# A change to a kernel

A Trainium2 kernel in raw Bass. Each change is traced through the code before it is run; then its result is given, and at the end why.

## The inputs

The reference program's inputs, by name, type and shape:

~~~text
L0_attn_x: float32 [4, 512, 512]
L0_attn_wq: float32 [2048, 512]
L0_attn_wk: float32 [512, 512]
L0_attn_wv: float32 [512, 512]
L0_attn_wo: float32 [512, 2048]
L0_attn_q_norm_w: float32 [2048]
L0_attn_k_norm_w: float32 [512]
L0_ffn_gate_w: float32 [1408, 512]
L0_ffn_up_w: float32 [1408, 512]
L0_ffn_down_w: float32 [512, 1408]
L0_ffn_gate_s: float32 [1408]
L0_ffn_up_s: float32 [1408]
L0_ffn_down_s: float32 [512]
~~~

## The kernel

This version passes the check below. Parts that the changes do not touch are left out, as marked.

~~~python
from contextlib import ExitStack
import concourse.bass as bass
import numpy as np
from concourse import mybir
F32 = mybir.dt.float32
F32R = mybir.dt.float32r
F16 = mybir.dt.float16
ACT = mybir.ActivationFunctionType
ALU = mybir.AluOpType
P = 128
B, T, D = 4, 512, 512
H, G, HD = 32, 8, 64
REP = H // G
WINDOW = 256
INTER = 1408
KC = D // P
TT = T // P
QC, KVC = H * HD // P, G * HD // P
WQKV = (H + 2 * G) * HD
NB = WINDOW // P + 1
WIN = NB * P
IC = INTER // P
RMS_EPS, LN_EPS = 1e-6, 1e-5
BIG = 1e30
VSCALE = 1024.0
NGEMM = QC + KVC + TT
NSQ = QC + KVC - 2
TAIL_BANKS = (6, 0)
Z_BANKS = (1, 2, 3, 5)
QK_RING = 4
LATE = 3
ROOT_AT, LATE_INVERSE_AT = (QC + 2, QC + KVC + 1), 4
WBLOCKS = WQKV // T
WEIGHTS_DUE = (1, 5, 9, 13, QC + 2)
UNITS = 2 * TT * REP
LAG = TT + 1
STEP = 6
START = 4
STATS_AT, NORM_AT = 3, 5
LAGS = {"split": 3, "scores": 0, "transpose": 2, "exps": 0, "weigh": 4, "take": 5, "invert_sums": 6}
COUPLE_LAGS = {**LAGS, "take": 6, "invert_sums": 7}
OF_FOUR_HEADS = ("take", "invert_sums")
DRAIN = max(COUPLE_LAGS.values())
RING = 4
PIECE = 3
DMA = 16
RATIO = 2.0 ** (-8.0 / H)
TINY = 1e-30
V_COLS = 2 * HD + 2
O_COLS = HD + 1
CONSTANTS = 6
LOW_BITS = 0xFFFF
PARTS = 3
BITS_AT = (19, 20, 21)
S1_END, S2_END = 50244, 45212
def projection_schedule():
    order, norms, late = [], iter(range(LATE)), iter(range(LATE, QC + KVC))
    for n in range(NGEMM):
        if n in ROOT_AT:
            order += [("root", ROOT_AT.index(n)), ("inverse" if n == ROOT_AT[0] else "last inverse", ROOT_AT.index(n))]
        order.append(("gemm", n))
        order += [("late norm", f) for _, f in zip(range(1), late)]
        if n == LATE_INVERSE_AT:
            order.append(("late inverse", 1))
        if NGEMM - LATE <= n + 1 < NGEMM:
            order += [("norm", f) for _, f in zip(range(1), norms)]
    return order
def feed_forward_pieces():
    return [(kind, c, min(PIECE, IC - c)) for c in range(0, IC, PIECE) for kind in ("gate", "up", "down")]
SCHEDULE = projection_schedule()
PIECES = feed_forward_pieces()
Z_AT = (7, 8)
def feed_forward_slots():
    slots = []
    for m in range(B):
        for c in range(IC):
            slots.append(("chunk", m, c))
            if m < B - 1 and c in Z_AT:
                slots.append(("z", m + 1, Z_AT.index(c)))
    return slots
LATE_UNITS = (2, 4, 18, 20)
LATE_NORMS = {}
for _k, _f in enumerate(range(LATE, QC + KVC)):
    LATE_NORMS[_k // len(LATE_UNITS), LATE_UNITS[_k % len(LATE_UNITS)]] = _f
def late_norms(n, first, end):
    return [LATE_NORMS[n, u] for u in LATE_UNITS if first <= u < end and (n, u) in LATE_NORMS]
SLOTS = feed_forward_slots()
def due(n, u):
    for stage, lag in (LAGS if n < LAG else COUPLE_LAGS).items():
        nn, uu = divmod(UNITS * n + u - lag, UNITS)
        if 0 <= nn < B * TT and (stage not in OF_FOUR_HEADS or uu % REP == REP - 1):
            yield stage, nn, uu
def at_least(eng, sem, value):
    if isinstance(value, int) and value <= 0:
        return
    eng.wait_ge(sem, value)
def part_products(a_hi, a_lo, b_hi, b_lo):
    return ((a_hi, b_hi), (a_lo, b_hi), (a_hi, b_lo))
def window(i):
    first = max(0, i - NB + 1)
    return first, i - first + 1, (first - i + NB - 1) * P
def qk_stores(b, f):
    return DMA * ((QC + KVC) // QK_RING * b + f // QK_RING)
def sandwich_layer(nc, x, wqT, wkT, wvT, woT, q_norm, k_norm, gateT, upT, downT, gate_s, up_s, down_s, out):
    x_t = x.rearrange("b (i p) d -> b p i d", p=P)
    out_t = out.rearrange("b (i p) d -> b p i d", p=P)
    x_flat = x.rearrange("b (i p) d -> (b i) p d", p=P)
    q_scr = nc.dram_tensor("q_scr", [B * H, HD, 2, T], F32, kind="Internal").ap()
    k_scr = nc.dram_tensor("k_scr", [B * G, HD, 2, T], F32, kind="Internal").ap()
    v_scr = nc.dram_tensor("v_scr", [B * G, P, TT, V_COLS], F16, kind="Internal").ap()
    o_scr = nc.dram_tensor("o_scr", [B * TT, TT, P, 2 * REP * HD], F32, kind="Internal").ap()
    vn_scr = nc.dram_tensor("vn_scr", [P, G * HD], F32, kind="Internal").ap()
    z_scr = nc.dram_tensor("z_scr", [B * TT, P, D], F32, kind="Internal").ap()
    with ExitStack() as ctx:
        def sb(scope, name, shape, dt=F32):
            return scope.enter_context(nc.sbuf_tensor(name, shape, dt))
        def sem(name):
            return ctx.enter_context(nc.semaphore(name))
        def sems(names):
            return [sem(name) for name in names.split()]
        bank = [ctx.enter_context(nc.psum_tensor(f"bank{i}", [P, 512], F32)) for i in range(8)]
# ... lines 122 to 144 left out
            qn_raw = sb(s1, "qn_raw", [P, QC])
            norm_w = sb(s1, "norm_w", [P, QC + KVC])
            with ExitStack() as before_norms:
                w_stage = sb(before_norms, "w_stage", [P, 2, KC, T])
            qk = sb(s1, "qk", [P, QK_RING, 2, T], F32R)
        with ExitStack() as s2:
            q_st = sb(s2, "q_st", [P, 2, REP, T], F32R)
            k_st = sb(s2, "k_st", [P, 2, 2, T], F32R)
            v_st = sb(s2, "v_st", [P, 2, TT, V_COLS], F16)
            bias1, _ = [sb(s2, name, [P, REP, WIN]) for name in ("bias1", "spare4")]
            v_norm = sb(s2, "v_norm", [P, G + 2, HD])
            u_sb = sb(s2, "u_sb", [P, RING, WIN])
            low = sb(s2, "low", [P, RING])
            p_sb = sb(s2, "p_sb", [P, RING, WIN])
            pT_hi = sb(s2, "pT_hi", [P, RING, WIN], F16)
            pT_lo = sb(s2, "pT_lo", [P, RING, WIN], F16)
            inv_sum = sb(s2, "inv_sum", [P, 2, REP])
            sb(s2, "spare", [P, REP * HD])
            o_raw = sb(s2, "o_raw", [P, 2, REP, O_COLS])
            o_mid = sb(s2, "o_mid", [P, REP, HD])
            o_out = sb(s2, "o_out", [P, TT, REP, HD])
            f_bits = sb(s2, "f_bits", [P, PARTS, D])
            used_bits = sb(s2, "used_bits", [P, D])
# ... lines 168 to 210 left out
        v_ones = sem("v_ones")
        qk_stored, v_stored = sems("qk_stored0 qk_stored1 qk_stored2 qk_stored3"), sem("v_stored")
        held = sem("held")
        heads_loaded, v_loaded, o_stored, wo_loaded = sems("heads_loaded0 heads_loaded1"), sems("v_loaded0 v_loaded1"), sems("o_stored0 o_stored1 o_stored2 o_stored3"), sem("wo_loaded")
        dist_ready, bias_ready, vn_loaded = sems("dist_ready bias_ready vn_loaded")
        s_psum, u_ready, p_ready, pT_psum, pT_hi_ready, pT_ready, pv_done = sems(
            "s_psum u_ready p_ready pT_psum pT_hi_ready pT_ready pv_done")
        inv_sum_ready, o_raw_ready, o_mid_ready, o_ready = sems(
            "inv_sum_ready o_raw_ready o_mid_ready o_ready")
        tile_loaded = sems("tile_loaded0 tile_loaded1")
        wo_hi_ready, wo_ready, res1_loaded, oT_psum, oT_hi_ready, oT_ready, oT_used = sems(
            "wo_hi_ready wo_ready res1_loaded oT_psum oT_hi_ready oT_ready oT_used")
        y_stats, y_moments, y_var, y_rstd, y_normed, z_ready, z_stored = sems(
            "y_stats y_moments y_var y_rstd y_normed z_ready z_stored")
        bits_loaded, bits_ready, bits_masked, lo_counted, lo_summed = sems(
            "bits_loaded bits_ready bits_masked lo_counted lo_summed")
        f_loaded = sems("f_loaded0 f_loaded1")
        f_hi_ready, f_ready, scales_loaded, z_loaded, z_stats, z_moments, z_var, z_rstd, z_normed = sems(
            "f_hi_ready f_ready scales_loaded z_loaded z_stats z_moments z_var z_rstd z_normed")
        zT_psum, zT_hi_ready, zT_ready, gu_psum, silu_ready, hid_ready, h_hi_ready, h_ready = sems(
            "zT_psum zT_hi_ready zT_ready gu_psum silu_ready hid_ready h_hi_ready h_ready")
        down_done, ys_ready, f_stats, f_moments, f_var, f_rstd, f_normed, f_sum, last_sum, res_loaded, out_stored = sems(
            "down_done ys_ready f_stats f_moments f_var f_rstd f_normed f_sum last_sum res_loaded out_stored")
        def piece(j):
            kind, at, size = PIECES[j]
            if kind == "down":
                src = f_stage[:, j % 2, 0:size * D].rearrange("p (c d) -> p c d", c=size)
                return (src, *(dn[at // PIECE][:, part] for part in range(2)))
            src = f_stage[:, j % 2, 0:KC * P * size].rearrange("p (k n) -> p k n", k=KC)
            g = ("gate", "up").index(kind)
            return (src, *(gu[at // PIECE][:, part, :, g] for part in range(2)))
        def hidden(m, c):
            if m < B - 1:
                return [h[:, (IC * m + c) % 2].rearrange("p (i t) -> p i t", i=TT) for h in (h_hi, h_lo)]
            cols = slice(P * (c % PIECE), P * (c % PIECE) + P)
            return [gu[c // PIECE][:, part, :, 0, cols] for part in range(2)]
        block = ctx.enter_context(nc.Block())
        def hold(eng):
            eng.sem_inc(held, 1)
        @block.sync
        def _(sp):
            w_src = [wqT[:, T * j:T * j + T] for j in range(H * HD // T)] + [wkT, wvT]
            def load_weights(j):
                at_least(sp, w_ready, j - 1)
                sp.dma_start(w_stage[:, j % 2], w_src[j].rearrange("(k p) n -> p k n", p=P)).then_inc(w_loaded[j % 2], DMA)
# ... lines 256 to 286 left out
            def store_qk(b, f):
                sp.wait_ge(qk_ready, (QC + KVC) * b + f + 1)
                scr, head = (q_scr, b * H + 2 * f) if f < QC else (k_scr, b * G + 2 * (f - QC))
                sp.dma_start(scr[bass.ds(head, 2)].rearrange("h d t n -> (h d) t n"),
                             qk[:, f % QK_RING].bitcast(F32)).then_inc(qk_stored[f % QK_RING], DMA)
            def stage1_stored(batches):
                for s in range(QK_RING):
                    sp.wait_ge(qk_stored[s], qk_stores(batches, 0))
                sp.wait_ge(v_stored, DMA * batches)
            def load_heads(n, s):
                at_least(sp, s_psum, UNITS * (n - 1) + UNITS // 2 * (s + 1))
                g = 2 * n + s
                for copy in range(2):
                    sp.dma_start(k_st[copy:P:2, s].bitcast(F32), k_scr[g]).then_inc(heads_loaded[s], DMA)
                sp.dma_start(q_st[:, s].bitcast(F32),
                             q_scr[g * REP:g * REP + REP].rearrange("h d t n -> (d t) h n")).then_inc(heads_loaded[s], DMA)
            def load_values(n, s):
                at_least(sp, pv_done, UNITS * (n - 1) + UNITS // 2 * (s + 1))
                sp.dma_start(v_st[:, s], v_scr[2 * n + s]).then_inc(v_loaded[s], DMA)
# ... lines 306 to 309 left out
            def store_o(n, s, i):
                sp.wait_ge(o_ready, 2 * TT * n + TT * s + i + 1)
                sp.dma_start(o_scr[n, i, :, s * REP * HD:(s + 1) * REP * HD],
                             o_out[:, i].rearrange("p r d -> p (r d)")).then_inc(o_stored[i], DMA)
            def load_o(t):
                b, i = divmod(t, TT)
                at_least(sp, oT_psum, 4 * (t - 1))
                sp.wait_ge(o_stored[i], DMA * 2 * TT * (b + 1))
                hold(sp)
                sp.dma_start(o_in[:, t % 2], o_scr[b * TT:b * TT + TT, i].rearrange("g p c -> p g c")).then_inc(tile_loaded[t % 2], DMA)
            def load_residual(t):
                at_least(sp, z_ready, t)
                sp.dma_start(x_res[:], x_flat[t]).then_inc(res1_loaded, DMA)
            def store_z(t):
                sp.wait_ge(z_ready, t + 1)
                sp.dma_start(z_scr[t], z_out[:]).then_inc(z_stored, DMA)
            def load_wo(group):
                at_least(sp, wo_ready, TT * group)
                hold(sp)
                sp.dma_start(wo_stage[:], woT.rearrange("(g c p) d -> g p c d", g=QC // TT, p=P)[bass.ds(group, 1)]
                             .rearrange("a p c d -> p (a c) d")).then_inc(wo_loaded, DMA)
            def load_bits(t):
                at_least(sp, bits_ready, PARTS * t)
                hold(sp)
                for part, w in enumerate((gateT, upT, downT)):
                    flat = w.rearrange("(p a) n -> p (a n)", p=P).rearrange("p (k c) -> k p c", c=D)
                    sp.dma_start(f_bits[:, part], flat[bass.ds(t, 1)].rearrange("a p c -> p (a c)")).then_inc(bits_loaded, DMA)
            def store_late(n, first, end):
                for f in late_norms(n, first, end):
                    store_qk(B - 1, f)
                    if f == QC + KVC - 1:
                        stage1_stored(B)
            def attend(n):
                tile = n - LAG
                if n:
                    load_heads(n, 1)
                    store_o(n - 1, 1, 2)
                    load_values(n, 1)
                    store_o(n - 1, 1, 3)
                    if tile < 0:
                        load_wo(n - 1)
                    else:
                        load_bits(tile)
                store_late(n, 0, UNITS // 2)
                store_o(n, 0, 0)
                if tile > 0:
                    store_z(tile - 1)
                if tile >= 0:
                    load_residual(tile)
                store_o(n, 0, 1)
                if n + 1 < B * TT:
                    load_heads(n + 1, 0)
                store_o(n, 0, 2)
                if n + 1 < B * TT:
                    load_values(n + 1, 0)
                if tile + 1 >= 0:
                    load_o(tile + 1)
                store_o(n, 0, 3)
                store_late(n, UNITS // 2, UNITS)
                for i in range(TT // 2):
                    store_o(n, 1, i)
            sp.wait_ge(gemm_done, NGEMM * B)
            sp.dma_start(v_norm[:, 0:G].rearrange("p g d -> p (g d)"), vn_scr).then_inc(vn_loaded, DMA)
            sp.dma_start(v_norm[:, G:G + 2].rearrange("p g d -> p (g d)"), vn_scr[:, 0:2 * HD]).then_inc(vn_loaded, DMA)
            for n in range(B * TT):
                attend(n)
            for i in range(TT // 2, TT):
                store_o(B * TT - 1, 1, i)
            def load_z(tile, m, done):
                sp.dma_start(tile[:], z_scr[bass.ds(TT * m, TT)].rearrange("i p d -> p i d")).then_inc(done, DMA)
            def load_piece(j):
                kind, at, size = PIECES[j]
                at_least(sp, f_ready, j - 1)
                if kind == "down":
                    src = downT[P * at:P * (at + size), :].rearrange("(c p) d -> p c d", p=P)
                    dst = f_stage[:, j % 2, 0:size * D].rearrange("p (c d) -> p c d", c=size)
                else:
                    src = (gateT if kind == "gate" else upT)[:, P * at:P * (at + size)].rearrange("(k p) n -> p k n", p=P)
                    dst = f_stage[:, j % 2, 0:KC * P * size].rearrange("p (k n) -> p k n", k=KC)
                sp.dma_start(dst, src).then_inc(f_loaded[j % 2], DMA)
            load_o(B * TT - TT)
            for i in range(TT):
                sp.wait_ge(o_stored[i], DMA * 2 * B * TT)
            sp.wait_ge(z_stored, DMA * (B * TT - LAG - 1))
            sp.wait_ge(lo_counted, 1)
            load_z(z_in, 0, z_loaded)
# ... lines 396 to 409 left out
            store_z(B * TT - 1)
            sp.wait_ge(z_stored, DMA * B * TT)
            sp.wait_ge(z_normed, TT)
            load_z(z_in, 1, z_loaded)
            for j in range(TT + 1, len(PIECES)):
                load_piece(j)
            def store_out(m):
                sp.wait_ge(f_sum, TT * m + TT)
                sp.dma_start(out_t[m], y_s[:]).then_inc(out_stored, DMA)
# ... lines 419 to 431 left out
        def _(pool):
# ... lines 433 to 438 left out
            nc.gpsimd.affine_select(out=ident[:], in_=ident[:], compare_op=ALU.not_equal, fill=1.0, base=0,
                                    pattern=[[-1, P]], channel_multiplier=1).then_inc(const_ready, 1)
            def inverse_root(count, var_ready, value, done):
                pool.wait_ge(var_ready, value)
                nc.gpsimd.tensor_tensor(out=rstd[:, 0:count], in0=var_eps[:, 0:count], in1=minus_half[:, 0:count],
                                        op=ALU.pow).then_inc(done, 1)
# ... lines 445 to 452 left out
            nc.gpsimd.affine_select(out=dist[:], in_=dist[:], compare_op=ALU.is_ge, fill=BIG, base=WINDOW,
                                    pattern=[[-1, WIN]], channel_multiplier=1).then_inc(dist_ready, 1)
            pool.wait_ge(dist_ready, 2 + H + 4 * REP)
            nc.gpsimd.affine_select(out=dist[:], in_=dist[:], compare_op=ALU.is_ge, fill=BIG, base=0,
                                    pattern=[[1, WIN]], channel_multiplier=-1).then_inc(dist_ready, 1)
            pool.wait_ge(dist_ready, 3 + H + 4 * REP)
            def make_bias(n, s):
                at_least(pool, u_ready, UNITS * (n - 1) + UNITS // 2 * (s + 1))
                hold(pool)
                nc.gpsimd.tensor_tensor(out=bias[s][:], in0=dist[:].unsqueeze(1).broadcast_to([P, REP, WIN]),
                                        in1=slopes[:, 2 * REP * (n % TT) + REP * s:2 * REP * (n % TT) + REP * s + REP].unsqueeze(2).broadcast_to([P, REP, WIN]),
                                        op=ALU.mult).then_inc(bias_ready, 1)
# ... lines 465 to 477 left out
            def split_wo(group, i):
                chunk = bass.ds(TT * group + i, 1)
                pool.wait_ge(wo_loaded, DMA * (group + 1))
                hold(pool)
                nc.gpsimd.tensor_copy(wo_hi[:, chunk], wo_stage[:, i:i + 1]).then_inc(wo_hi_ready, 1)
                pool.wait_ge(wo_hi_ready, TT * group + i + 1)
                hold(pool)
                nc.gpsimd.tensor_tensor(out=wo_lo[:, chunk], in0=wo_stage[:, i:i + 1], in1=wo_hi[:, chunk].bitcast(F32),
                                        op=ALU.subtract).then_inc(wo_ready, 1)
            def split_late(n, first, end):
                for f in late_norms(n, first, end):
                    pool.wait_ge(qk_hi_ready, (QC + KVC) * (B - 1) + f + 1)
                    pool.wait_ge(qk_ready, (QC + KVC) * (B - 1) + f)
                    nc.gpsimd.tensor_tensor(out=qk[:, f % QK_RING, 1], in0=raw[:, f], in1=qk[:, f % QK_RING, 0].bitcast(F32),
                                            op=ALU.subtract).then_inc(qk_ready, 1)
            def add_residual(t):
                pool.wait_ge(y_normed, t + 1)
                pool.wait_ge(res1_loaded, DMA * (t + 1))
                at_least(pool, z_stored, DMA * t)
                nc.gpsimd.tensor_tensor(out=z_out[:], in0=y_n[:], in1=x_res[:], op=ALU.add).then_inc(z_ready, 1)
            def attend(n):
                tile = n - LAG
# ... lines 500 to 539 left out
            def add_z(m, i):
                pool.wait_ge(f_normed, TT * m + i + 1)
                nc.gpsimd.tensor_tensor(out=y_s[:, i], in0=y_s[:, i], in1=z_in[:, i], op=ALU.add).then_inc(f_sum, 1)
# ... lines 543 to 554 left out
        def _(act):
            act.wait_ge(const_ready, CONSTANTS)
            nc.scalar.activation(warm[:], ones[:, 0:1], ACT.Sqrt)
            def round_xT(b):
                for kc in range(KC):
                    act.wait_ge(xT_psum, KC * b + kc + 1)
                    if kc < KC - 1:
                        at_least(act, xT_used, (KC - 1) * (b - 1) + kc + 1)
                    else:
                        at_least(act, gemm_done, NGEMM * b)
                    nc.scalar.activation(xT_hi[:, kc], bank[4 + kc][:], ACT.Copy).then_inc(xT_hi_ready, 1)
            def norm(b, f):
                if f:
                    round_raw(b, f - 1)
                if f == QC + KVC - 1:
                    round_raw(b, f)
            def round_weights(j):
                act.wait_ge(w_loaded[j % 2], DMA * (j // 2 + 1))
                if j == WBLOCKS - 1:
                    act.wait_ge(v_scaled, 1)
                nc.scalar.activation(w_hi[:, j], w_stage[:, j % 2], ACT.Copy).then_inc(w_hi_ready, 1)
            def square_v():
                act.wait_ge(w_loaded[1], DMA * WBLOCKS // 2)
                for kc in range(KC):
                    nc.scalar.activation(raw[:, QC + kc], w_stage[:, 1, kc], ACT.Square).then_inc(v_squared, 1)
            def norm_of_v():
                act.wait_ge(v_norm_psum, 1)
                nc.scalar.activation(raw[:, QC + KVC - 1], bank[7][:], ACT.Sqrt, scale=VSCALE ** -2,
                                     bias=eps_tiny[:]).then_inc(v_norm_ready, 1)
            def round_raw(b, f):
                act.wait_ge(scaled, (QC + KVC) * b + f + 1)
                at_least(act, qk_stored[f % QK_RING], qk_stores(b, f))
                nc.scalar.activation(qk[:, f % QK_RING, 0], raw[:, f], ACT.Copy).then_inc(qk_hi_ready, 1)
            def project(b, last=False):
                first = isinstance(b, int) and b == 0
                for kind, n in SCHEDULE:
# ... lines 591 to 601 left out
                    elif kind == "gemm" and n < QC + KVC:
# ... lines 603 to 612 left out
                        at_least(act, qk_ready, (QC + KVC) * (b - 1) + n + 1)
                        nc.scalar.activation(raw[:, n], bank[n % 4][:], ACT.Copy).then_inc(raw_ready, 1)
                        if n in (0, QC):
                            at_least(act, ssq_psum, 2 * (b - 1) + n // QC + 1)
# ... lines 617 to 622 left out
                    elif kind == "gemm":
# ... lines 624 to 628 left out
                        nc.scalar.activation(v_out[:, :, i, HD:2 * HD], bank[n % 4][:].rearrange("p (g d) -> p g d", g=G),
                                             ACT.Copy).then_inc(v_hi_ready, 1)
            round_weights(0)
            round_xT(0)
# ... lines 633 to 637 left out
            def exps(n, u):
                A, i, r = UNITS * n + u, u // REP % TT, u % REP
                a, w = 2 * TT * n + u // REP, P * window(i)[1]
                act.wait_ge(u_ready, A + 1)
                at_least(act, pT_psum, A - RING + 1)
                nc.scalar.activation(p_sb[:, u % RING, 0:w], u_sb[:, u % RING, 0:w], ACT.Exp, scale=-1.0,
                                     bias=low[:, u % RING:u % RING + 1]).then_inc(p_ready, 1)
            def round_pT(n, u):
                A, w = UNITS * n + u, P * window(u // REP % TT)[1]
                act.wait_ge(pT_psum, A + 1)
                at_least(act, pv_done, A - RING + 1)
                nc.scalar.activation(pT_hi[:, u % RING, 0:w], bank[2 + u % 2][:, 0:w], ACT.Copy).then_inc(pT_hi_ready, 1)
            def take_values(n, u):
                a = 2 * TT * n + u // REP
                act.wait_ge(pv_done, UNITS * n + u + 1)
                at_least(act, o_mid_ready, a - 1)
                nc.scalar.activation(o_raw[:, u // REP % 2].rearrange("p r d -> p (r d)"),
                                     bank[4 + u // REP % 2][:, 0:REP * O_COLS], ACT.Copy).then_inc(o_raw_ready, 1)
            def round_oT(t, m, banks=(6,)):
                act.wait_ge(oT_psum, 4 * t + m + 1)
                at_least(act, oT_used, 4 * t + m - 1)
                nc.scalar.activation(oT_hi[:, m % 2].rearrange("p c n -> p (c n)"), bank[banks[m % len(banks)]][:], ACT.Copy).then_inc(oT_hi_ready, 1)
            def unit_work(n, u):
                for stage, nn, uu in due(n, u):
                    work = {"transpose": round_pT, "exps": exps, "take": take_values}.get(stage)
                    if work:
                        work(nn, uu)
            for n in range(B * TT):
                tile = n - LAG
                for u in range(UNITS):
                    unit_work(n, u)
                    if n == 0 and u == 0:
                        round_raw(B - 1, LATE - 1)
                    for f in late_norms(n, u - 1, u):
                        round_raw(B - 1, f)
                    m, at = divmod(u - START - 1, STEP)
                    if tile >= 0 and m in range(4) and at == 0:
                        round_oT(tile, m)
            for u in range(UNITS, UNITS + DRAIN):
                unit_work(B * TT - 1, u)
                if u == UNITS + 1:
                    round_oT(B * TT - LAG, 0, TAIL_BANKS)
            def finish_tile(t):
                for m in range(1, 4):
                    round_oT(t, m, TAIL_BANKS)
                if t + 1 < B * TT:
                    round_oT(t + 1, 0, TAIL_BANKS)
            def round_zT(m, banks, chunks):
                for kc, at in zip(chunks, banks):
                    act.wait_ge(zT_psum, KC * m + kc + 1)
                    nc.scalar.activation(zT_hi[m % 2][:, kc], bank[at][:], ACT.Copy).then_inc(zT_hi_ready, 1)
            def round_piece(j):
                src, hi, _ = piece(j)
                act.wait_ge(f_loaded[j % 2], DMA * (j // 2 + 1))
                nc.scalar.activation(hi, src, ACT.Copy).then_inc(f_hi_ready, 1)
            for k in range(LAG):
                finish_tile(B * TT - LAG + k)
# ... lines 695 to 700 left out
            for slot, (kind, m, c) in enumerate(SLOTS):
# ... lines 702 to 707 left out
                C = IC * m + c
# ... lines 709 to 712 left out
                if m < B - 1:
                    at_least(act, down_done, C - 1)
                nc.scalar.activation(hidden(m, c)[0], hid[:].rearrange("p (i t) -> p i t", i=TT), ACT.Copy).then_inc(h_hi_ready, 1)
                if m == 0 and c + 3 < len(PIECES):
                    if c == 0:
                        act.wait_ge(oT_used, 4 * B * TT)
                    if c == 2 * PIECE:
                        act.wait_ge(z_stored, DMA * B * TT)
                    round_piece(c + 3)
        @block.vector
        def _(dve):
            def layer_stats(k, loaded, value, tiles, stats_ready, moments_ready, var_ready):
                count = len(tiles)
                dve.wait_ge(loaded, value)
                for i, tile in enumerate(tiles):
                    nc.vector.bn_stats(stats[:, i], tile).then_inc(stats_ready, 1)
                for i in range(count):
                    dve.wait_ge(stats_ready, count * k + i + 1)
                    hold(dve)
                    nc.vector.bn_aggr(moments[:, i], stats[:, i]).then_inc(moments_ready, 1)
                dve.wait_ge(moments_ready, count * k + count)
                nc.vector.tensor_scalar_add(var_eps[:, 0:count], moments[:, 0:count, 1], LN_EPS).then_inc(var_ready, 1)
            def first_stats():
                for i in range(TT):
                    dve.wait_ge(tile_in[i], DMA)
                    nc.vector.bn_stats(stats[:, i], x_in[:, i]).then_inc(ln_stats, 1)
                    if i:
                        dve.wait_ge(ln_stats, i)
                        nc.vector.bn_aggr(moments[:, i - 1], stats[:, i - 1]).then_inc(ln_moments, 1)
                dve.wait_ge(ln_stats, TT)
                nc.vector.bn_aggr(moments[:, TT - 1], stats[:, TT - 1]).then_inc(ln_moments, 1)
                dve.wait_ge(ln_moments, TT)
                nc.vector.tensor_scalar_add(var_eps[:], moments[:, :, 1], LN_EPS).then_inc(ln_var, 1)
            def layer_norm(k, dst, src, i, rstd_ready, normed):
                dve.wait_ge(rstd_ready, k + 1)
                nc.vector.tensor_scalar(dst, src, moments[:, i, 0:1], rstd[:, i:i + 1], ALU.subtract, ALU.mult).then_inc(normed, 1)
            def stats_x(b):
                layer_stats(b, x_loaded, DMA * b, [x_in[:, i] for i in range(TT)], ln_stats, ln_moments, ln_var)
            def norm_x(b):
                for i in range(TT):
                    layer_norm(b, x_in[:, i], x_in[:, i], i, ln_rstd, ln_done)
            def split_xT(b):
                for kc in range(KC):
                    dve.wait_ge(xT_hi_ready, KC * b + kc + 1)
                    nc.vector.tensor_tensor(xT_lo[:, kc], bank[4 + kc][:], xT_hi[:, kc].bitcast(F32), ALU.subtract).then_inc(xT_ready, 1)
            def split_weights(j):
                dve.wait_ge(w_hi_ready, j + 1)
                nc.vector.tensor_tensor(w_lo[:, j], w_stage[:, j % 2], w_hi[:, j].bitcast(F32), ALU.subtract).then_inc(w_ready, 1)
            def scale_v():
                dve.wait_ge(w_loaded[1], DMA * WBLOCKS // 2)
                dve.wait_ge(v_norm_ready, 1)
                nc.vector.reciprocal(inv_rms[:, 1], raw[:, QC + KVC - 1]).then_inc(v_inv_ready, 1)
                dve.wait_ge(v_inv_ready, 1)
                nc.vector.tensor_tensor(w_stage[:, 1], w_stage[:, 1], inv_rms[:, 1:2].broadcast_to([P, KC, T]), ALU.mult).then_inc(v_scaled, 1)
            def split_raw(b, f):
                dve.wait_ge(qk_hi_ready, (QC + KVC) * b + f + 1)
                nc.vector.tensor_tensor(qk[:, f % QK_RING, 1], raw[:, f], qk[:, f % QK_RING, 0].bitcast(F32), ALU.subtract).then_inc(qk_ready, 1)
            def scale_raw(b, f):
                dve.wait_ge(inv_ready, 2 * b + f // QC + 1)
                nc.vector.scalar_tensor_tensor(raw[:, f], raw[:, f], norm_w[:, f:f + 1], inv_rms[:, f // QC],
                                               ALU.mult, ALU.mult).then_inc(scaled, 1)
            def inverse(b, n):
                dve.wait_ge(root_ready, 2 * b + n + 1)
                nc.vector.reciprocal(inv_rms[:, n], inv_rms[:, n]).then_inc(inv_ready, 1)
            def norm(b, f):
                scale_raw(b, f)
                if f:
                    split_raw(b, f - 1)
                if f == QC + KVC - 1:
                    split_raw(b, f)
# ... lines 783 to 828 left out
            def add_bias(n, u):
                A, i = UNITS * n + u, u // REP % TT
                _, tiles, at = window(i)
                w = P * tiles
                if u % (UNITS // 2) == 0:
                    dve.wait_ge(bias_ready, 2 * n + 2 * u // UNITS + 1)
                dve.wait_ge(s_psum, A + 1)
                at_least(dve, p_ready, A - RING + 1)
                hold(dve)
                nc.vector.tensor_tensor_reduce(out=u_sb[:, u % RING, 0:w], in0=bank[u % 2][:, 0:w],
                                               in1=bias[2 * u // UNITS][:, u % REP, at:at + w], scale=1.0, scalar=BIG,
                                               op0=ALU.add, op1=ALU.min, accum_out=low[:, u % RING:u % RING + 1]).then_inc(u_ready, 1)
            def split_pT(n, u):
                w = P * window(u // REP % TT)[1]
                dve.wait_ge(pT_hi_ready, UNITS * n + u + 1)
                nc.vector.tensor_tensor(pT_lo[:, u % RING, 0:w], bank[2 + u % 2][:, 0:w], pT_hi[:, u % RING, 0:w],
                                        ALU.subtract).then_inc(pT_ready, 1)
            def invert_sums(n, u):
                a = 2 * TT * n + u // REP
                dve.wait_ge(o_raw_ready, a + 1)
                at_least(dve, o_mid_ready, a - 1)
                nc.vector.reciprocal(inv_sum[:, u // REP % 2], o_raw[:, u // REP % 2, :, HD]).then_inc(inv_sum_ready, 1)
            def split_oT(t, m, banks=(6,)):
                dve.wait_ge(oT_hi_ready, 4 * t + m + 1)
                nc.vector.tensor_tensor(oT_lo[:, m % 2].rearrange("p c n -> p (c n)"), bank[banks[m % len(banks)]][:],
                                        oT_hi[:, m % 2].rearrange("p c n -> p (c n)").bitcast(F32), ALU.subtract).then_inc(oT_ready, 1)
            def stats_y(t, acc):
                layer_stats(t, oT_used, 4 * t + 4, [acc[:]], y_stats, y_moments, y_var)
            def norm_y(t, acc):
                at_least(dve, z_ready, t)
                layer_norm(t, y_n[:], acc[:], 0, y_rstd, y_normed)
            def gather_bits(t, part):
                dve.wait_ge(bits_loaded, DMA * PARTS * (t + 1))
                at_least(dve, bits_ready, PARTS * t + part)
                hold(dve)
                new, used = (a.bitcast(mybir.dt.int32) for a in (f_bits[:, part], used_bits[:]))
                if t == 0 and part == 0:
                    nc.vector.tensor_copy(used, new).then_inc(bits_ready, 1)
                else:
                    nc.vector.tensor_tensor(used, used, new, ALU.bitwise_or).then_inc(bits_ready, 1)
            def unit_work(n, u):
                for stage, nn, uu in due(n, u):
                    work = {"scores": add_bias, "split": split_pT, "invert_sums": invert_sums}.get(stage)
                    if work:
                        work(nn, uu)
            for n in range(B * TT):
                tile = n - LAG
                for u in range(UNITS):
                    unit_work(n, u)
                    if n == 0 and u == 0:
                        split_raw(B - 1, LATE - 1)
                    for f in late_norms(n, u, u + 1):
                        scale_raw(B - 1, f)
                    m, at = divmod(u - START - 2, STEP)
                    if tile >= 0 and m in range(4) and at == 0:
                        split_oT(tile, m)
                    if tile > 0 and u == STATS_AT:
                        stats_y(tile - 1, bank[7])
                    if tile > 0 and u == NORM_AT:
                        norm_y(tile - 1, bank[7])
                    if tile >= 0 and u in BITS_AT:
                        gather_bits(tile, BITS_AT.index(u))
            for u in range(UNITS, UNITS + DRAIN):
                unit_work(B * TT - 1, u)
                if u == UNITS + 2:
                    split_oT(B * TT - LAG, 0, TAIL_BANKS)
                if u == UNITS + STATS_AT:
                    stats_y(B * TT - LAG - 1, bank[7])
            def stats_z(m):
                layer_stats(m, z_loaded, DMA * (m + 1), [z_in[:, i] for i in range(TT)], z_stats, z_moments, z_var)
            def norm_z(m):
                at_least(dve, out_stored, DMA * (m - 1))
                for i in range(TT):
                    layer_norm(m, y_s[:, i], z_in[:, i], i, z_rstd, z_normed)
            def split_zT(m, banks, chunks):
                for kc, at in zip(chunks, banks):
                    dve.wait_ge(zT_hi_ready, KC * m + kc + 1)
                    nc.vector.tensor_tensor(zT_lo[m % 2][:, kc], bank[at][:], zT_hi[m % 2][:, kc].bitcast(F32), ALU.subtract).then_inc(zT_ready, 1)
            def split_piece(j):
                src, hi, lo = piece(j)
                dve.wait_ge(f_hi_ready, j + 1)
                nc.vector.tensor_tensor(lo, src, hi.bitcast(F32), ALU.subtract).then_inc(f_ready, 1)
            def count_bits():
                dve.wait_ge(bits_ready, PARTS * (B * TT - LAG))
                low = used_bits[:].bitcast(mybir.dt.int32)
                nc.vector.tensor_scalar(low, low, LOW_BITS, None, ALU.bitwise_and).then_inc(bits_masked, 1)
                dve.wait_ge(bits_masked, 1)
                nc.vector.tensor_reduce(lo_count[:], low, mybir.AxisListType.X, ALU.max).then_inc(lo_counted, 1)
            def finish_tile(k):
                t, acc_before = B * TT - LAG + k, bank[7 - 3 * (k % 2)]
                split_oT(t, 1, TAIL_BANKS)
                if k == 1:
                    norm_z(0)
                if k:
                    stats_y(t - 1, acc_before)
                split_oT(t, 2, TAIL_BANKS)
                norm_y(t - 1, acc_before)
                split_oT(t, 3, TAIL_BANKS)
                if k < LAG - 1:
                    split_oT(t + 1, 0, TAIL_BANKS)
                if k == 0:
                    stats_z(0)
                if k in (1, 2, 3):
                    split_piece(k - 1)
# ... lines 933 to 939 left out
            def scale_y(m, i):
                nc.vector.tensor_tensor(y_s[:, i], bank[4 + i][:], down_sc[:], ALU.mult).then_inc(ys_ready, 1)
            dve.wait_ge(scales_loaded, 3 * DMA)
            for slot, (kind, m, c) in enumerate(SLOTS):
# ... lines 944 to 947 left out
                C = IC * m + c
# ... lines 949 to 982 left out
        def _(pe):
# ... lines 984 to 999 left out
            def sum_squares(b, n):
                pe.wait_ge(acc_ready, NSQ * b + (NSQ if n else QC - 1))
                pe.wait_ge(sq_ready, (QC + KVC) * b + (QC + KVC if n else QC))
                at_least(pe, root_ready, 2 * (b - 1) + n + 1)
                if n and isinstance(b, int) and b == 0:
                    pe.wait_ge(v_norm_ready, 1)
                nc.tensor.matmul(bank[6 + n][:], ones[:], sum_sq[:, n], start=True, stop=True).then_inc(ssq_psum, 1)
# ... lines 1007 to 1059 left out
            def transpose_p(n, u):
                A, tiles = UNITS * n + u, window(u // REP % TT)[1]
                pe.wait_ge(p_ready, A + 1)
                if n == 0 and u < 2:
                    pe.wait_ge(v_ready, TT * (B - 1) + 2 + u + 1)
                at_least(pe, pT_ready, A - 1)
                for j in range(tiles):
                    mm = nc.tensor.transpose(bank[2 + u % 2][:, P * j:P * j + P], p_sb[:, u % RING, P * j:P * j + P], ident[:])
                mm.then_inc(pT_psum, 1)
            def weigh_values(n, u):
                A, s, r, ring = UNITS * n + u, 2 * u // UNITS, u % REP, u % RING
                key, tiles, _ = window(u // REP % TT)
                acc = bank[4 + u // REP % 2][:, O_COLS * r:O_COLS * (r + 1)]
                pe.wait_ge(pT_ready, A + 1)
                if u % (UNITS // 2) == 0:
                    pe.wait_ge(v_loaded[s], DMA * (n + 1))
                if r == 0:
                    at_least(pe, o_raw_ready, 2 * TT * n + u // REP - 1)
                for j in range(tiles):
                    hi, lo = pT_hi[:, ring, P * j:P * j + P], pT_lo[:, ring, P * j:P * j + P]
                    v_hi, v_lo = v_st[:, s, key + j, HD:HD + O_COLS], v_st[:, s, key + j, 0:HD]
                    nc.tensor.matmul(acc, hi, v_hi, start=(j == 0), stop=False, skip_group_check=True)
                    nc.tensor.matmul(acc[:, 0:HD], hi, v_lo, start=False, stop=False, skip_group_check=True)
                    mm = nc.tensor.matmul(acc, lo, v_hi, start=False, stop=(j == tiles - 1), skip_group_check=True)
                mm.then_inc(pv_done, 1)
            def transpose_o(t, m, banks=(6,)):
                if m == 0:
                    pe.wait_ge(tile_loaded[t % 2], DMA * (t // 2 + 1))
                at_least(pe, oT_ready, 4 * t + m + 1 - len(banks))
                for c in range(4):
                    mm = nc.tensor.transpose(bank[banks[m % len(banks)]][:, P * c:P * c + P], o_in[:, t % 2, m, P * c:P * c + P], ident[:])
                mm.then_inc(oT_psum, 1)
            def project_o(t, m, products, acc):
                for j in products:
                    if j == 0:
                        pe.wait_ge(oT_ready, 4 * t + m + 1)
                    c, k = divmod(j, 3)
                    chunk = 4 * m + c
                    lhs, rhs = part_products(oT_hi[:, m % 2, c], oT_lo[:, m % 2, c], wo_hi[:, chunk], wo_lo[:, chunk])[k]
                    mm = nc.tensor.matmul(acc[:], lhs, rhs, start=(chunk == 0 and k == 0), stop=(chunk == QC - 1 and k == 2))
                    if j == 11:
                        mm.then_inc(oT_used, 1)
            def unit_work(n, u):
                for stage, nn, uu in due(n, u):
                    if stage == "weigh" and n < LAG:
                        weigh_values(nn, uu)
                    elif stage == "weigh":
                        if u % 2 == 0:
                            if (n, u) != (LAG, 0):
                                weigh_values(*((nn, uu - 1) if uu else (nn - 1, UNITS - 1)))
                            weigh_values(nn, uu)
                    elif stage in ("scores", "transpose"):
                        {"scores": scores, "transpose": transpose_p}[stage](nn, uu)
            pe.wait_ge(root_ready, 2 * B)
            for n in range(B * TT):
                tile = n - LAG
                for u in range(UNITS):
                    unit_work(n, u)
                    if tile >= 0:
                        m, at = divmod(u - START, STEP)
                        if m in range(4) and at == 0:
                            transpose_o(tile, m)
                        m, at = divmod(u - START - 4, STEP)
                        if m in range(4):
                            if m == 0 and at == 0:
                                at_least(pe, y_normed, tile)
                                if tile == 0:
                                    pe.wait_ge(wo_ready, QC)
                            project_o(tile, m, (2 * at,) if u % 2 == 0 else (2 * at - 1, 2 * at, 2 * at + 1), bank[7])
            for u in range(UNITS, UNITS + DRAIN):
                unit_work(B * TT - 1, u)
                if u == UNITS:
                    transpose_o(B * TT - LAG, 0, TAIL_BANKS)
                if u == UNITS + LAGS["weigh"]:
                    weigh_values(B * TT - 1, UNITS - 1)
            def finish_tile(t):
                acc = bank[4 + 3 * ((t - B * TT + LAG) % 2)]
                at_least(pe, y_normed, t - 1)
                for m in range(4):
                    if m < 3:
                        transpose_o(t, m + 1, TAIL_BANKS)
                    elif t + 1 < B * TT:
                        transpose_o(t + 1, 0, TAIL_BANKS)
                    project_o(t, m, range(12), acc)
            def transpose_z(m, banks, chunks):
                pe.wait_ge(z_normed, TT * m + TT)
                for kc, at in zip(chunks, banks):
                    for i in range(TT):
                        mm = nc.tensor.transpose(bank[at][:, P * i:P * i + P], y_s[:, i, P * kc:P * kc + P], ident[:])
                    mm.then_inc(zT_psum, 1)
# ... lines 1150 to 1160 left out
            def products(lhs, rhs, exact):
                return [p for k, p in enumerate(part_products(*lhs, *rhs)) if k != {"lhs": 1, "rhs": 2}.get(exact)]
            def accumulate(acc, products, first, last):
                for k, (lhs, rhs) in enumerate(products):
                    mm = nc.tensor.matmul(acc, lhs, rhs, start=(first and k == 0), stop=(last and k == len(products) - 1))
                return mm
            def banks_read(slot):
                if slot < 2:
                    return
                kind, m, c = SLOTS[slot - 2]
                if kind == "chunk":
                    pe.wait_ge(hid_ready, IC * m + c + 1)
                else:
                    pe.wait_ge(zT_ready, KC * m + 2 * c + 2)
            def gate_and_up(m, c, at, exact):
                if m == 0 and c % PIECE == 0:
                    pe.wait_ge(f_ready, c + 2)
                if c == 0:
                    pe.wait_ge(zT_ready, KC * m + KC)
                for g in range(2):
                    for kc in range(KC):
                        w = [gu[c // PIECE][:, part, kc, g, P * (c % PIECE):P * (c % PIECE) + P] for part in range(2)]
                        mm = accumulate(bank[at + g][:], products(w, (zT_hi[m % 2][:, kc], zT_lo[m % 2][:, kc]), "lhs" if exact else None),
                                        kc == 0, kc == KC - 1)
                    mm.then_inc(gu_psum, 1)
            def down_tile(m, c, i, exact):
                h = [x[:, i] for x in hidden(m, c)]
                w = [dn[c // PIECE][:, part, c % PIECE] for part in range(2)]
                return accumulate(bank[4 + i][:], products(h, w, "rhs" if exact else None), c == 0, c == IC - 1)
            def down(m, c, exact):
                if m == 0 and c % PIECE == 0:
                    pe.wait_ge(f_ready, c + 3)
                    if c == 0:
                        pe.wait_ge(y_normed, B * TT)
                pe.wait_ge(h_ready, IC * m + c + 1)
                for i in range(TT):
                    if c == 0:
                        at_least(pe, ys_ready, TT * (m - 1) + i + 1)
                    mm = down_tile(m, c, i, exact)
                mm.then_inc(down_done, 1)
# ... lines 1201 to 1224 left out
def kernel(L0_attn_x, L0_attn_wq, L0_attn_wk, L0_attn_wv, L0_attn_wo, L0_attn_q_norm_w, L0_attn_k_norm_w,
# ... lines 1226 to 1228 left out
    def columns(a):
        return a.reshape(-1, P).T
# ... lines 1231 to 1238 left out
    args = {name: nc.dram_tensor(name, a.shape, mybir.dt.from_np(a.dtype), kind="ExternalInput").ap() for name, a in arrays.items()}
    out = nc.dram_tensor("out", (B, T, D), F32, kind="ExternalOutput").ap()
# ... lines 1241 to 1244 left out
~~~

## The check

Each version is built for the chip and then run in the instruction-level simulator with its race detector on. The run must end, and the outputs must be finite and agree with the reference within bounds. A version can fail by a data race, a semaphore race, a deadlock, NaN or inf, wrong values, a read of memory that it has not written, or a refusal by the build. The simulator fills memory that was never written with NaN and refuses most reads of bytes that still belong to an earlier tile.

## Change 1, to the kernel above

~~~diff
--- before.py
+++ after.py
@@ -34,9 +34,9 @@
 WEIGHTS_DUE = (1, 5, 9, 13, QC + 2)
 UNITS = 2 * TT * REP
 LAG = TT + 1
-STEP = 6
-START = 4
-STATS_AT, NORM_AT = 3, 5
+TRANSPOSE_AT = {28: 0, 5: 1, 12: 2, 19: 3}
+PRODUCTS = {3: 2, 5: 2, 7: 2, 9: 3, 11: 3, 13: 3, 15: 2, 17: 2, 19: 2, 21: 2, 23: 3, 25: 2, 27: 2, 29: 2, 31: 2}
+TAKE_Y_AT, STATS_AT, NORM_AT = 1, 1, 5
 LAGS = {"split": 3, "scores": 0, "transpose": 2, "exps": 0, "weigh": 4, "take": 5, "invert_sums": 6}
 COUPLE_LAGS = {**LAGS, "take": 6, "invert_sums": 7}
 OF_FOUR_HEADS = ("take", "invert_sums")
@@ -90,6 +90,20 @@
         nn, uu = divmod(UNITS * n + u - lag, UNITS)
         if 0 <= nn < B * TT and (stage not in OF_FOUR_HEADS or uu % REP == REP - 1):
             yield stage, nn, uu
+def transposed_at(n, u):
+    if u in TRANSPOSE_AT:
+        m = TRANSPOSE_AT[u]
+        tile = n - LAG + (m == 0)
+        if tile >= 0:
+            yield tile, m
+def products_at():
+    first, table = 0, {}
+    for u in range(min(PRODUCTS), UNITS):
+        count = PRODUCTS.get(u, 1)
+        table[u] = [divmod(j, 12) for j in range(first, first + count)]
+        first += count
+    return table
+PRODUCTS_AT = products_at()
 def at_least(eng, sem, value):
     if isinstance(value, int) and value <= 0:
         return
@@ -151,7 +165,9 @@
             q_st = sb(s2, "q_st", [P, 2, REP, T], F32R)
             k_st = sb(s2, "k_st", [P, 2, 2, T], F32R)
             v_st = sb(s2, "v_st", [P, 2, TT, V_COLS], F16)
-            bias1, _ = [sb(s2, name, [P, REP, WIN]) for name in ("bias1", "spare4")]
+            bias1 = sb(s2, "bias1", [P, REP, WIN])
+            y_raw = sb(s2, "y_raw", [P, D])
+            sb(s2, "spare4", [P, REP * WIN - D])
             v_norm = sb(s2, "v_norm", [P, G + 2, HD])
             u_sb = sb(s2, "u_sb", [P, RING, WIN])
             low = sb(s2, "low", [P, RING])
@@ -220,8 +236,8 @@
         tile_loaded = sems("tile_loaded0 tile_loaded1")
         wo_hi_ready, wo_ready, res1_loaded, oT_psum, oT_hi_ready, oT_ready, oT_used = sems(
             "wo_hi_ready wo_ready res1_loaded oT_psum oT_hi_ready oT_ready oT_used")
-        y_stats, y_moments, y_var, y_rstd, y_normed, z_ready, z_stored = sems(
-            "y_stats y_moments y_var y_rstd y_normed z_ready z_stored")
+        y_taken, y_stats, y_moments, y_var, y_rstd, y_normed, z_ready, z_stored = sems(
+            "y_taken y_stats y_moments y_var y_rstd y_normed z_ready z_stored")
         bits_loaded, bits_ready, bits_masked, lo_counted, lo_summed = sems(
             "bits_loaded bits_ready bits_masked lo_counted lo_summed")
         f_loaded = sems("f_loaded0 f_loaded1")
@@ -352,6 +368,8 @@
                         load_bits(tile)
                 store_late(n, 0, UNITS // 2)
                 store_o(n, 0, 0)
+                if tile + 1 >= 0:
+                    load_o(tile + 1)
                 if tile > 0:
                     store_z(tile - 1)
                 if tile >= 0:
@@ -362,8 +380,6 @@
                 store_o(n, 0, 2)
                 if n + 1 < B * TT:
                     load_values(n + 1, 0)
-                if tile + 1 >= 0:
-                    load_o(tile + 1)
                 store_o(n, 0, 3)
                 store_late(n, UNITS // 2, UNITS)
                 for i in range(TT // 2):
@@ -657,6 +673,10 @@
                 act.wait_ge(oT_psum, 4 * t + m + 1)
                 at_least(act, oT_used, 4 * t + m - 1)
                 nc.scalar.activation(oT_hi[:, m % 2].rearrange("p c n -> p (c n)"), bank[banks[m % len(banks)]][:], ACT.Copy).then_inc(oT_hi_ready, 1)
+            def take_y(t):
+                act.wait_ge(oT_used, 4 * t + 4)
+                at_least(act, y_normed, t)
+                nc.scalar.activation(y_raw[:], bank[7][:], ACT.Copy).then_inc(y_taken, 1)
             def unit_work(n, u):
                 for stage, nn, uu in due(n, u):
                     work = {"transpose": round_pT, "exps": exps, "take": take_values}.get(stage)
@@ -670,13 +690,12 @@
                         round_raw(B - 1, LATE - 1)
                     for f in late_norms(n, u - 1, u):
                         round_raw(B - 1, f)
-                    m, at = divmod(u - START - 1, STEP)
-                    if tile >= 0 and m in range(4) and at == 0:
-                        round_oT(tile, m)
+                    if tile > 0 and u == TAKE_Y_AT:
+                        take_y(tile - 1)
+                    for t, m in transposed_at(n, u - 1):
+                        round_oT(t, m)
             for u in range(UNITS, UNITS + DRAIN):
                 unit_work(B * TT - 1, u)
-                if u == UNITS + 1:
-                    round_oT(B * TT - LAG, 0, TAIL_BANKS)
             def finish_tile(t):
                 for m in range(1, 4):
                     round_oT(t, m, TAIL_BANKS)
@@ -879,19 +898,17 @@
                         split_raw(B - 1, LATE - 1)
                     for f in late_norms(n, u, u + 1):
                         scale_raw(B - 1, f)
-                    m, at = divmod(u - START - 2, STEP)
-                    if tile >= 0 and m in range(4) and at == 0:
-                        split_oT(tile, m)
+                    for t, m in transposed_at(n, u - 2):
+                        split_oT(t, m)
                     if tile > 0 and u == STATS_AT:
                         stats_y(tile - 1, bank[7])
                     if tile > 0 and u == NORM_AT:
-                        norm_y(tile - 1, bank[7])
+                        dve.wait_ge(y_taken, tile)
+                        norm_y(tile - 1, y_raw)
                     if tile >= 0 and u in BITS_AT:
                         gather_bits(tile, BITS_AT.index(u))
             for u in range(UNITS, UNITS + DRAIN):
                 unit_work(B * TT - 1, u)
-                if u == UNITS + 2:
-                    split_oT(B * TT - LAG, 0, TAIL_BANKS)
                 if u == UNITS + STATS_AT:
                     stats_y(B * TT - LAG - 1, bank[7])
             def stats_z(m):
@@ -1115,21 +1132,18 @@
                 tile = n - LAG
                 for u in range(UNITS):
                     unit_work(n, u)
+                    for t, m in transposed_at(n, u):
+                        transpose_o(t, m)
                     if tile >= 0:
-                        m, at = divmod(u - START, STEP)
-                        if m in range(4) and at == 0:
-                            transpose_o(tile, m)
-                        m, at = divmod(u - START - 4, STEP)
-                        if m in range(4):
-                            if m == 0 and at == 0:
-                                at_least(pe, y_normed, tile)
+                        for m, j in PRODUCTS_AT.get(u, ()):
+                            if m == 0 and j == 0:
+                                at_least(pe, y_stats, tile)
+                                at_least(pe, y_taken, tile)
                                 if tile == 0:
                                     pe.wait_ge(wo_ready, QC)
-                            project_o(tile, m, (2 * at,) if u % 2 == 0 else (2 * at - 1, 2 * at, 2 * at + 1), bank[7])
+                            project_o(tile, m, (j,), bank[7])
             for u in range(UNITS, UNITS + DRAIN):
                 unit_work(B * TT - 1, u)
-                if u == UNITS:
-                    transpose_o(B * TT - LAG, 0, TAIL_BANKS)
                 if u == UNITS + LAGS["weigh"]:
                     weigh_values(B * TT - 1, UNITS - 1)
             def finish_tile(t):
~~~

### Trace

1. Hunks in diff order.
 - Constants: `STEP` and `START` go. `TRANSPOSE_AT` and `PRODUCTS` arrive, `STATS_AT` moves from 3 to 1, and `TAKE_Y_AT` is 1.
 - Helpers `transposed_at` and `products_at` are added.
 - SBUF: `spare4` is split into `y_raw` [P, 512] and a remainder.
 - Semaphore `y_taken` is added.
 - SP: `load_o(tile + 1)` moves ahead of `store_z`, `load_residual` and the head loads.
 - ACT: `take_y` copies bank 7 to `y_raw`, `round_oT` is rescheduled, and the tail call goes.
 - DVE: `split_oT` is rescheduled, `norm_y` reads `y_raw`, and the tail call goes.
 - PE: transposes and products are rescheduled. The wait on `y_normed` becomes waits on `y_stats` and `y_taken`.

2. Do the product counts cover 4 × 12? Units run 3..31. The odd units give 2+2+2+3+3+3+2+2+2+2+3+2+2+2+2 = 34, and the 14 even units give one each, so 48. Group 0 is u 3..9, group 1 u 10..16, group 2 u 17..23, group 3 u 24..31. `start` falls only on (0,0) and `stop` only on (3,11).

3. Are the transposed parts ready? `split_oT` runs at u = 30 (previous n), 7, 14 and 21, and products start at 3, 10, 17 and 24. Bank 6 is rewritten behind `at_least(pe, oT_ready, 4 * t + m + 1 - len(banks))`, for m=0 of tile t a wait for 4t, met by the split at u=21. The two-slot `oT_hi` is guarded by `oT_used >= 4t+m-1`. At u=29 for the next tile's m=0 this needs group 2 of the old tile, finished at u=23. At u=6, 13 and 20 the needed groups are also already issued. No cycle appears.

4. First trip: n=4, u=28 gives tile 0, m=0. Bank 6 served stage 1, and `pe.wait_ge(root_ready, 2 * B)` precedes the loop. Last trip: n=15, u=28 gives tile 11 = `B*TT-LAG`, exactly the removed tail transpose. `TAIL_BANKS` also puts m=0 in bank 6, so the tail's m=1 in bank 0 and m=2 in bank 6 still match the counts (`oT_ready` 44 and 45).

5. Can the earlier `load_o` hang or read early? At n=4 it waits for `o_stored[0] >= 128`: stores n=0..3, two each, the last issued at the end of `attend(3)`. `store_o(4,0,0)` is already issued at that wait, as it was in the old order. Its `o_ready` comes from `finish_o`, partly left out. At n=15, t=11 needs `o_stored[3] >= 384`, reached by n=11. Slot reuse waits for `oT_psum >= 4(t-1)`, the end of tile t-2, whose last transpose is at u=19 of the preceding iteration. `tile_loaded[1]` for t=11 needs 96, six odd loads. The residual and z transfers behind it do not feed it.

6. `y_raw` space: REP·WIN = 1536 words, now 512 + 1024, so the total is unchanged. Could it overlay stage-1 data still used by the late norms? There are 17 of them, the last (f=19) at n=4, u=2. SP runs `store_late(4,0,16)` with `stage1_stored(B)` before `load_o(0)`. That load leads through `tile_loaded`, PE and `oT_used` to `take_y(0)` at n=6. Ordered.

7. Who writes `y_raw` before `norm_y` reads it? `take_y(tile-1)` does, and `dve.wait_ge(y_taken, tile)` closes the read. Overwriting waits through `at_least(act, y_normed, t)`. PSUM to SBUF is legal for ScalarE, and Copy keeps fp32.

8. PE lost its `y_normed` wait before restarting bank 7. The remaining readers are `bn_stats` (`y_stats >= tile`) and the copy (`y_taken >= tile`), both waited. At n=6, u=3 both are 1. Both readers sit at u=1 and need only PE work up to (n,1), so there is no circular wait. `moments` is rewritten by the next `bn_aggr` only behind DVE's own wait on `y_stats`, which a `bn_stats` issued after `norm_y` increments. `rstd` and `var_eps` cross to Pool, whose `attend` is partly left out.

9. Are the two readers of bank 7 ordered against each other? ACT runs, at u=1:
 `act.wait_ge(oT_used, 4 * t + 4)` then `activation(y_raw[:], bank[7][:], ACT.Copy)`.
 DVE runs, at u=1: `layer_stats(t, oT_used, 4 * t + 4, [acc[:]], ...)`, that is `bn_stats(stats[:, 0], bank[7][:])`.
 For n=6, t=0 both are released by `oT_used >= 4`. The copy increments `y_taken`, and DVE waits on that only at u=5, after the stats. ACT's other wait, `y_normed >= t`, concerns the earlier tile. ACT never waits on `y_stats` here. Neither reader waits for the other.

10. Does `unit_work` separate them by accident? At u=1 ACT does `exps(n,1)`, which waits on `add_bias(n,1)`, and `round_pT(n-1,31)`. DVE's preceding `add_bias(n,1)` waits on scores and on `p_ready` four units back. Those are program neighbours with no edge from the copy to `bn_stats` or back. Each covers all 128 partitions and 512 columns, so every quadrant overlaps.

11. Does read against read matter? The Trainium skill's PSUM page says two different engines on one bank and quadrant at once raise a collision, ScalarE read with VectorE read included, and that such readers mostly return wrong data. The printed hi/lo pairs differ from this: `split_pT` waits on `pT_hi_ready`, `split_oT` on `oT_hi_ready` and `split_xT` on `xT_hi_ready`, so ACT has finished before DVE reads the same bank. The bank 7 pair repeats for n = 6..15.

12. Tail: `stats_y(10, bank[7])` at u=33 has no `take_y` beside it. `norm_y(10)` reads bank 7 on DVE, and PE reuses bank 7 for tile 12 behind `y_normed >= 11`. Closed.

13. Weighing: product counts, transposes, slots, loads and the `y_raw` handover close. What stays open is the ACT copy and the DVE `bn_stats` on bank 7, both freed by the same `oT_used` value. It would be met first at n=6, u=1. The remaining doubt is whether the detector counts two reads of one bank. The forecast is a PSUM bank conflict reported as a race.

Verdict before the run: it fails with a data race (chance of passing: 40 in 100).

### Result

The version failed with a data race.

~~~text
PsumBankConflict: PSUM bank conflict (core 0): Activation READ(bank7) and the earlier DVE READ(bank7) both use PSUM bank 7, partitions 0-31, and nothing orders them: the earlier instruction is DVE instruction #950 and engine Activation is only synchronized with DVE instructions through #949.
Prior Instruction I-9225 : DVE BNStats wait:S[oT_used]>=4 out=[dt.float32@stats_set:[[24, 128], [1, 6]]] in=[dt.float32@bank7_set:[[512, 128], [1, 512]]]  update:S[y_stats]++1
Current Instruction I-4538 : ACT Activation wait:S[oT_used]>=4 out=[dt.float32@y_raw_set:[[512, 128], [1, 512]]] in=[dt.float32@bank7_set:[[512, 128], [1, 512]], 0, 1, 0] func=ActivationFunctionType.Copy  update:S[y_taken]++1
~~~

## Trying a fix

Step 9 found this fault: DVE #950, I-9225, is `bn_stats` reading bank 7, and I-4538 is the `take_y` copy. Both wait for `oT_used` >= 4, so t=0. The copy must also wait for `y_stats`; DVE's order stays unchanged.

~~~diff
--- before.py
+++ after.py
@@ -676,4 +676,5 @@
             def take_y(t):
                 act.wait_ge(oT_used, 4 * t + 4)
+                act.wait_ge(y_stats, t + 1)
                 at_least(act, y_normed, t)
                 nc.scalar.activation(y_raw[:], bank[7][:], ACT.Copy).then_inc(y_taken, 1)
~~~

Each `stats_y(t)` adds one to `y_stats`, so t + 1 means the read of bank 7 has ended before the copy. DVE reaches it before waiting for `y_taken` at u=5, so no cycle arises. No space is added. Remaining doubt: the first conflict may have hidden a fault at n=7 or later, or an overlay of `y_raw` in left-out lines. A pass is likely. Chance of passing: 84 in 100.

The patched version passed the check.

The run confirms that the added wait closes the conflict and that the doubts about n=7 or later and about left-out lines, the latter a guess, met no fault; the patched version was not run on a chip. It cures the fault and gives up only the overlap of copy and statistics. "The copy must also wait" is too strong: `stats_y` could instead read `y_raw` once `y_taken` is counted.

## Why change 1 failed

The deciding rule is from the Trainium skill's PSUM page: two engines on one bank and quadrant collide, ScalarE read with VectorE read included. In the attention loop of the kernel before the change DVE alone read bank 7, for both statistics and norm. The change added the ACT copy in `take_y` as a second reader, with nothing that orders it against `bn_stats`. On a chip an overlap raises `PSUM_COLLISION` and mostly corrupts the reads.

The trace in hindsight. The forecast was right, and step 9 decided it. Step 10 correctly found no edge after `add_bias(n,1)`, though it omits `take_values(n-1, 27)`, which ACT also runs at u=1. One small false step is 5: "reached by n=11". `store_o(11, 1, 3)`, the 24th store to `o_stored[3]`, is issued in `attend(12)` by `store_o(n - 1, 1, 3)`; n=15 is still later. Step 5 leaves `finish_o` and step 8 leaves Pool's `attend` to left-out lines; the patched version passed without a change to either. The first result settles step 13's doubt: the detector does count two reads of one bank.

To carry over. When a change adds a copy of a PSUM bank on ACT beside a DVE read of that bank, check whether they touch the same quadrants and, if so, whether semaphore waits, direct or through other engines, order one reader after the other. A wait that both share on the producer does not order them against each other, and two reads that overlap in time there collide.
